# Two-layer dense graph attention network in raw Bass with hand-placed semaphores: layer norm, split float32r products, and a software pipeline of 512-column score chunks over five engines

A Trainium2 kernel in raw Bass, reviewed for correctness before it was run.

## The reference

~~~python
import numpy as np
import jax
import jax.numpy as jnp
def _softmax(x, axis=-1):
    return jax.nn.softmax(x, axis=axis)
def _gelu(x):
    return jax.nn.gelu(x, approximate=True)
def _silu(x):
    return jax.nn.silu(x)
def _sigmoid(x):
    return jax.nn.sigmoid(x)
def _layernorm(x, axis=-1, eps=1e-05):
    m = jnp.mean(x, axis=axis, keepdims=True)
    v = jnp.var(x, axis=axis, keepdims=True)
    return (x - m) / jnp.sqrt(v + eps)
def _scatter_add(tgt, idx, src, axis=0):
    return tgt.at[idx].add(src)
def _segment_sum(src, seg, n):
    return jax.ops.segment_sum(src, seg, n)
kernel_name = 'mk_adj_preln_d1_adj_r2_8e7f77'
def setup_inputs(seed: int=0):
    np.random.seed(seed)
    _w = jnp.asarray
    def _rec_inputs():
        import jax
        import jax.numpy as jnp
        _gk = jax.random.key(seed)
        x = -0.0002928 + 1 * jax.random.normal(jax.random.fold_in(_gk, 1), (4096, 256), jnp.float32)
        _a = jax.random.bernoulli(jax.random.fold_in(_gk, 2), 0.000976562, (4096, 4096))
        _a = jnp.logical_or(_a, jnp.swapaxes(_a, -1, -2))
        _a = jnp.logical_or(_a, jnp.eye(4096, dtype=bool))
        _af = _a.astype(jnp.float32)
        adj = _af
        return (x, adj)
    x, adj = _rec_inputs()
    def _L0_gnn_setup():
        import jax, jax.numpy as jnp
        import numpy as np
        N = 4096
        D = 256
        L = 2
        NEG_SLOPE = 0.01
        def _gat_layer(x, W, adj):
            proj = x @ W
            Wh, Ws = jnp.split(proj, 2, axis=-1)
            scores = Wh @ Ws.T
            a = jax.nn.softmax(scores, axis=-1) * adj
            out = a @ Wh
            out = out + x
            return jax.nn.leaky_relu(out, NEG_SLOPE)
        key = jax.random.key(seed)
        k1, k2, k3 = jax.random.split(key, 3)
        inputs = jax.random.normal(k1, (N, D), dtype=jnp.float32)
        adj = jax.random.randint(k2, (N, N), 0, 2).astype(jnp.float32)
        W_stack = jax.random.normal(k3, (L, D, 2 * D), dtype=jnp.float32) * (1.0 / np.sqrt(D))
        return {'inputs': inputs, 'adj': adj, 'W_stack': W_stack}
    _L0_gnn_all = _L0_gnn_setup()
    _L0_gnn_in = {k: v for k, v in _L0_gnn_all.items() if k in ('W_stack',)}
    del _L0_gnn_all
    return {'x': x, 'adj': adj, 'L0_gnn_W_stack': _L0_gnn_in['W_stack']}
def reference(x, adj, L0_gnn_W_stack):
    import jax
    import jax.numpy as jnp
    def _L0_gnn_ref(inputs, adj, W_stack):
        import jax, jax.numpy as jnp
        import numpy as np
        N = 4096
        D = 256
        L = 2
        NEG_SLOPE = 0.01
        def _gat_layer(x, W, adj):
            proj = x @ W
            Wh, Ws = jnp.split(proj, 2, axis=-1)
            scores = Wh @ Ws.T
            a = jax.nn.softmax(scores, axis=-1) * adj
            out = a @ Wh
            out = out + x
            return jax.nn.leaky_relu(out, NEG_SLOPE)
        x = inputs
        for l in range(W_stack.shape[0]):
            x = _gat_layer(x, W_stack[l], adj)
        return x
    h = jnp.maximum(_layernorm(x, axis=-1), 0.0)
    x = x + _L0_gnn_ref(h, adj, L0_gnn_W_stack)
    return x
_drawn_inputs = setup_inputs
def setup_inputs(seed=0):
    import zlib
    import numpy as np
    out = dict(_drawn_inputs(seed))
    spreads = {}
    factors = {'adj': 4.039, 'L0_gnn_W_stack': 3.695}
    for name, (base, spread) in spreads.items():
        noise = np.random.default_rng([zlib.crc32(name.encode()), seed]).standard_normal(out[name].shape)
        drawn = base * np.exp(spread * noise) if base else spread * noise
        out[name] = jnp.asarray(drawn.astype(out[name].dtype))
    for name, factor in factors.items():
        out[name] = (out[name] * factor).astype(out[name].dtype)
    return out
~~~

## The kernel

A first version; none has passed the check yet.

The kernel normalises x, applies relu, and runs two attention layers while keys and values for all 4096 rows stay in SBUF. The two projections for the scores are folded into one 256×256 weight. Every product but the one that makes this weight uses a high and a low float32r part, to stay close to fp32 at float32r speed. Score chunks move through copy and max, exp, mask, transpose, split and value product, each engine working at a fixed lag. Per-tile residual loads, output stores and feature stores are issued by the sync engine, the stores two steps behind the compute.

~~~python
from contextlib import ExitStack
import concourse.bass as bass
from concourse import mybir
F32 = mybir.dt.float32
F32R = mybir.dt.float32r
ALU = mybir.AluOpType
ACT = mybir.ActivationFunctionType
AX = mybir.AxisListType
P = 128
HI, LO = 0, 1
EPS = 1e-5
SLOPE = 0.01
PRODUCTS = ((HI, HI), (HI, LO), (LO, HI))
def gnn_kernel(nc, x_padded, adj, w_value, w_transposed, out):
    N, D = out.shape
    LAYERS = w_value.shape[0]
    TILES = N // P
    CW = 512
    CHUNKS = N // CW
    STEPS = TILES * CHUNKS
    BLOCKS = CW // P
    KD = D // P
    ROUND = 2 * CHUNKS
    ROUNDS = STEPS // ROUND
    PAIRS = TILES // 2
    LAG_EXP = CHUNKS
    LAG_TRANSPOSE = CHUNKS + 2
    LAG_VALUE = LAG_TRANSPOSE + 1
    LAG_FINISH = LAG_VALUE + 1
    LAG_FEATURE = LAG_FINISH + 2
    TAIL = LAG_FEATURE + 2
    LEAD = 2
    ADJ_SLOTS = 4
    adj_rows = adj.rearrange("(t p) n -> t p n", p=P)
    x_tiles = x_padded.rearrange("(t p) d -> t p d", p=P)
    out_tiles = out.rearrange("(t p) d -> t p d", p=P)
    x_flat = x_padded.rearrange("n d -> (n d)")
    out_flat = out.rearrange("n d -> (n d)")
    feature_dram = nc.dram_tensor("feature_dram", [TILES, P, KD * 2 * P], F32, kind="Internal").ap()
    with ExitStack() as ctx:
        def sb(name, shape, dt=F32):
            return ctx.enter_context(nc.sbuf_tensor(name, shape, dt))
        def ps(name):
            return ctx.enter_context(nc.psum_tensor(name, [P, CW], F32))
        def sem(name):
            return ctx.enter_context(nc.semaphore(name))
        keys = sb("keys", [P, KD, 2, N], F32R)
        values = sb("values", [P, TILES, 2, D], F32R)
        scores = sb("scores", [P, ROUND, CW])
        adj_ring = sb("adj_ring", [P, ADJ_SLOTS, 2 * CW])
        split = sb("split", [P, 4, 2 * CW], F32R)
        query = sb("query", [P, 2, KD, 2, P], F32R)
        staged = sb("staged", [P, 2, KD, 2, P], F32R)
        finished = sb("finished", [P, 2, D])
        residual = sb("residual", [P, D])
        addend = sb("addend", [P, D])
        low_part = sb("low_part", [P, D])
        ident = sb("ident", [P, P])
        chunk_max = sb("chunk_max", [P, 2, CHUNKS])
        neg_max = sb("neg_max", [P, 2])
        chunk_sum = sb("chunk_sum", [P, 2, CHUNKS])
        row_sum = sb("row_sum", [P, 1])
        inv_sum = sb("inv_sum", [P, 1])
        bn = sb("bn", [P, TILES, 6])
        mean = sb("mean", [P, TILES])
        rstd = sb("rstd", [P, TILES])
        var = sb("var", [P, TILES])
        tmp = sb("tmp", [P, TILES])
        x_all = scores[:, :, :].rearrange("p a (b d) -> p (a b) d", d=D)
        wt_raw = adj_ring[:, 0, :].rearrange("p (q d) -> p q d", d=D)
        wv_raw = adj_ring[:, 1, 0:KD * D].rearrange("p (q d) -> p q d", d=D)
        score_weight = split[:, 0, :].rearrange("p (e s d) -> p e s d", e=KD, s=2)
        value_weight = split[:, 1, :].rearrange("p (e s d) -> p e s d", e=KD, s=2)
        def pair_features(slot):
            return split[:, 2 + slot, :].rearrange("p (t e s r) -> p t e s r", t=2, e=KD, s=2)
        score_bank = [ps("score_bank0"), ps("score_bank1")]
        turn_bank = [ps("turn_bank0"), ps("turn_bank1")]
        sum_bank = [ps("sum_bank0"), ps("sum_bank1")]
        feature_bank = [ps("feature_bank0"), ps("feature_bank1")]
        ident_made = sem("ident_made")
        x_loaded = [sem(f"x_loaded{i}") for i in range(4)]
        stats_step = sem("stats_step")
        var_ready = sem("var_ready")
        sqrt_ready = sem("sqrt_ready")
        scaled = sem("scaled")
        weights_loaded = sem("weights_loaded")
        weight_product = sem("weight_product")
        weight_hi = sem("weight_hi")
        weight_lo = sem("weight_lo")
        pair_loaded = [sem("pair_loaded0"), sem("pair_loaded1")]
        key_product = sem("key_product")
        key_hi = sem("key_hi")
        key_lo = sem("key_lo")
        value_product = sem("value_product")
        value_hi = sem("value_hi")
        value_lo = sem("value_lo")
        adj_loaded = [sem(f"adj_loaded{i}") for i in range(ADJ_SLOTS)]
        query_loaded = [sem("query_loaded0"), sem("query_loaded1")]
        residual_loaded = sem("residual_loaded")
        scored = sem("scored")
        copied = sem("copied")
        maxed = sem("maxed")
        expd = sem("expd")
        masked = sem("masked")
        turned = sem("turned")
        split_hi = sem("split_hi")
        split_lo = sem("split_lo")
        summed = sem("summed")
        sum_ready = sem("sum_ready")
        inv_ready = sem("inv_ready")
        low_ready = sem("low_ready")
        finish_step = sem("finish_step")
        h_ready = sem("h_ready")
        h_stored = [sem("h_stored0"), sem("h_stored1")]
        feature_turned = sem("feature_turned")
        feature_hi = sem("feature_hi")
        feature_lo = sem("feature_lo")
        feature_stored = [sem("feature_stored0"), sem("feature_stored1")]
        def inside(k, c, lag):
            if isinstance(k, int):
                return 0 <= ROUND * k + c - lag < STEPS
            assert -ROUND <= c - lag < ROUND
            return True
        def done(layer, k, c, lag):
            return layer * STEPS + k * ROUND + (c - lag + 1)
        def later(k, c, lag, n):
            return not isinstance(k, int) or ROUND * k + c - lag >= n
        def tile(k, c):
            return k * 2 + c // CHUNKS
        def all_steps(eng, step):
            for c in range(ROUND):
                step(0, c)
            with eng.Fori(1, ROUNDS) as k:
                for c in range(ROUND):
                    step(k, c)
            for c in range(TAIL + LEAD):
                step(ROUNDS, c)
        block = ctx.enter_context(nc.Block())
        @block.sync
        def _(sp):
            for i in range(4):
                n = TILES // 4
                sp.dma_start(x_all[:, i * n:(i + 1) * n, :],
                             x_tiles[1 + i * n:1 + (i + 1) * n, :, :].rearrange("t p d -> p t d")
                             ).then_inc(x_loaded[i], 16)
            def store_tile(T, t, b):
                sp.wait_ge(h_ready, T + 1)
                sp.dma_start(out_tiles[bass.ds(t, 1), :, :].rearrange("o p d -> p (o d)"),
                             finished[:, b, :]).then_inc(h_stored[b], 16)
            def store_features(T, t, b):
                sp.wait_ge(feature_lo, T + 1)
                sp.dma_start(feature_dram[bass.ds(t, 1), :, :].rearrange("o p d -> p (o d)"),
                             staged[:, b, :, :, :].rearrange("p e s r -> p (e s r)").bitcast(F32)
                             ).then_inc(feature_stored[b], 16)
            with sp.Fori(0, PAIRS) as k:
                for b in range(2):
                    store_tile(k * 2 + b, k * 2 + b, b)
                    store_features(k * 2 + b, k * 2 + b, b)
            with sp.Fori(0, LAYERS) as layer:
                sp.wait_ge(masked, layer * STEPS)
                sp.dma_start(wt_raw, w_transposed[bass.ds(layer, 1), :, :].rearrange(
                    "o (q p) d -> p (o q) d", p=P)).then_inc(weights_loaded, 16)
                sp.dma_start(wv_raw, w_value[bass.ds(layer, 1), :, :].rearrange(
                    "o (q p) d -> p (o q) d", p=P)).then_inc(weights_loaded, 16)
                def load_adj(k, c, lag):
                    u = (c - lag) % ROUND
                    slot = u // 2 % ADJ_SLOTS
                    cols = slice(u % CHUNKS * CW, (u % CHUNKS + 2) * CW)
                    sp.dma_start(adj_ring[:, slot, :],
                                 adj_rows[bass.ds(tile(k, c - lag), 1), :, cols].rearrange(
                                     "o p n -> p (o n)")).then_inc(adj_loaded[slot], 16)
                def load_query(k, c):
                    b = c // CHUNKS % 2
                    sp.dma_start(query[:, b, :, :, :].rearrange("p e s r -> p (e s r)").bitcast(F32),
                                 feature_dram[bass.ds(tile(k, c), 1), :, :].rearrange(
                                     "o p d -> p (o d)")).then_inc(query_loaded[b], 16)
                with sp.Fori(0, PAIRS // 2) as k:
                    for b in range(2):
                        pair = layer * PAIRS + k * 2 + b
                        for par in range(2):
                            sp.wait_ge(feature_stored[par], (pair + 1) * 16)
                        sp.wait_ge(summed, layer * STEPS)
                        sp.wait_ge(value_product, layer * PAIRS + k * 2)
                        sp.dma_start(
                            split[:, 2 + b, :].bitcast(F32).rearrange("p (t f) -> p t f", t=2),
                            feature_dram[bass.ds(k * 4 + 2 * b, 2), :, :].rearrange("t p f -> p t f")
                        ).then_inc(pair_loaded[b], 16)
                sp.wait_ge(weight_lo, (layer + 1) * 2)
                for c in range(0, 2 * ADJ_SLOTS, 2):
                    load_adj(0, c, 0)
                load_query(0, 0)
                load_query(0, CHUNKS)
                def step(k, c):
                    if (c - LEAD) % 2 == 0 and inside(k, c, LEAD) and later(k, c, LEAD, 2 * ADJ_SLOTS):
                        sp.wait_ge(masked, done(layer, k, c, LEAD + 2 * ADJ_SLOTS - 1))
                        load_adj(k, c, LEAD)
                    if c % CHUNKS == 0 and inside(k, c, 0) and later(k, c, 0, 2 * CHUNKS):
                        sp.wait_ge(scored, done(layer, k, c, CHUNKS + 1))
                        load_query(k, c)
                    lag = LEAD + LAG_FINISH + 1 - CHUNKS
                    if (c - lag) % CHUNKS == 0 and inside(k, c, lag):
                        t = tile(k, c - lag)
                        b = ((c - lag) // CHUNKS) % 2
                        at = sp.snap(t * (P * D))
                        added = sp.snap(layer * (t + 1) * (P * D))
                        sp.wait_ge(h_stored[b], layer * (16 * PAIRS) + k * 16
                                   + 16 * ((c - lag) // ROUND + 1))
                        sp.wait_ge(h_ready, (layer + 1) * TILES + t)
                        sp.dma_start(residual[:, :], out_flat[bass.ds(at, P * D)].rearrange(
                            "(p d) -> p d", p=P)).then_inc(residual_loaded, 16)
                        sp.dma_start(addend[:, :], x_flat[bass.ds(added, P * D)].rearrange(
                            "(p d) -> p d", p=P)).then_inc(residual_loaded, 16)
                    lag = LEAD + CHUNKS - 1 + LAG_FINISH
                    if (c - lag) % CHUNKS == 0 and inside(k, c, lag):
                        t = tile(k, c - lag)
                        store_tile((layer + 1) * TILES + t, t, ((c - lag) // CHUNKS) % 2)
                    lag = LEAD + CHUNKS - 1 + LAG_FEATURE
                    if (c - lag) % CHUNKS == 0 and inside(k, c, lag):
                        t = tile(k, c - lag)
                        store_features((layer + 1) * TILES + t, t, ((c - lag) // CHUNKS) % 2)
                all_steps(sp, step)
            for b in range(2):
                sp.wait_ge(h_stored[b], (LAYERS + 1) * PAIRS * 16)
                sp.wait_ge(feature_stored[b], (LAYERS + 1) * PAIRS * 16)
        @block.tensor
        def _(pe):
            def turn_features(T, b):
                pe.wait_ge(h_ready, T + 1)
                pe.wait_ge(feature_lo, T - 1 if not isinstance(T, int) or T > 0 else 0)
                for e in range(KD):
                    last = nc.tensor.transpose(feature_bank[b][:, e * P:(e + 1) * P],
                                               finished[:, b, e * P:(e + 1) * P], ident[:, :])
                last.then_inc(feature_turned, 1)
            pe.wait_ge(ident_made, 2)
            for b in range(2):
                turn_features(b, b)
            with pe.Fori(1, PAIRS) as k:
                for b in range(2):
                    turn_features(k * 2 + b, b)
            with pe.Fori(0, LAYERS) as layer:
                pe.wait_ge(weights_loaded, (layer + 1) * 32)
                pe.wait_ge(h_ready, (layer + 1) * TILES)
                for e in range(KD):
                    for q in range(KD):
                        last = nc.tensor.matmul(sum_bank[0][:, e * D:(e + 1) * D],
                                                wt_raw[:, KD + q, e * P:(e + 1) * P], wt_raw[:, q, :],
                                                start=(q == 0), stop=(q == KD - 1))
                last.then_inc(weight_product, 1)
                with pe.Fori(0, PAIRS // 2) as k:
                    pe.wait_ge(weight_lo, (layer + 1) * 2)
                    for b in range(2):
                        pe.wait_ge(pair_loaded[b], layer * (8 * PAIRS) + (k + 1) * 16)
                        h = pair_features(b)
                        pe.wait_ge(key_lo, layer * PAIRS + k * 2)
                        for d in range(KD):
                            for e in range(KD):
                                for i, (a, m) in enumerate(PRODUCTS):
                                    last = nc.tensor.matmul(
                                        score_bank[b][:, d * 2 * P:(d + 1) * 2 * P],
                                        score_weight[:, e, a, d * P:(d + 1) * P], h[:, :, e, m, :],
                                        start=(e == 0 and i == 0), stop=(e == KD - 1 and i == 2))
                        last.then_inc(key_product, 1)
                        pe.wait_ge(value_lo, layer * PAIRS + k * 2)
                        for t in range(2):
                            for e in range(KD):
                                for i, (a, m) in enumerate(PRODUCTS):
                                    last = nc.tensor.matmul(
                                        turn_bank[b][:, t * D:(t + 1) * D],
                                        h[:, t, e, a, :], value_weight[:, e, m, :],
                                        start=(e == 0 and i == 0), stop=(e == KD - 1 and i == 2))
                        last.then_inc(value_product, 1)
                pe.wait_ge(key_lo, (layer + 1) * PAIRS)
                pe.wait_ge(value_lo, (layer + 1) * PAIRS)
                def score(k, c):
                    b = (c // CHUNKS) % 2
                    if c % CHUNKS == 0:
                        pe.wait_ge(query_loaded[b], layer * (16 * PAIRS) + k * 16 + 16)
                    if later(k, c, 0, 2):
                        pe.wait_ge(copied, done(layer, k, c, 2))
                    col = (c % CHUNKS) * CW
                    for e in range(KD):
                        for i, (a, m) in enumerate(PRODUCTS):
                            last = nc.tensor.matmul(score_bank[c % 2][:, :], query[:, b, e, a, :],
                                                    keys[:, e, m, col:col + CW],
                                                    start=(e == 0 and i == 0), stop=(e == KD - 1 and i == 2))
                    last.then_inc(scored, 1)
                def turn(k, c):
                    u = (c - LAG_TRANSPOSE) % ROUND
                    pe.wait_ge(masked, done(layer, k, c, LAG_TRANSPOSE))
                    if later(k, c, LAG_TRANSPOSE, 2):
                        pe.wait_ge(split_lo, done(layer, k, c, LAG_TRANSPOSE + 2))
                    for j in range(BLOCKS):
                        last = nc.tensor.transpose(turn_bank[u % 2][:, j * P:(j + 1) * P],
                                                   scores[:, u, j * P:(j + 1) * P], ident[:, :])
                    last.then_inc(turned, 1)
                def times_values(k, c):
                    u = (c - LAG_VALUE) % ROUND
                    t = u // CHUNKS
                    first, end = u % CHUNKS == 0, u % CHUNKS == CHUNKS - 1
                    pe.wait_ge(split_lo, done(layer, k, c, LAG_VALUE))
                    if first and later(k, c, LAG_VALUE, ROUND):
                        pe.wait_ge(h_ready, (layer + 1) * TILES + tile(k, c - LAG_VALUE) - 1)
                    for j in range(BLOCKS):
                        row = (u % CHUNKS) * BLOCKS + j
                        nc.tensor.matmul(sum_bank[t][:, :], split[:, u % 4, j * P:(j + 1) * P],
                                         values[:, row, :, :].rearrange("p s d -> p (s d)"),
                                         start=(first and j == 0), stop=False)
                        last = nc.tensor.matmul(sum_bank[t][:, 0:D],
                                                split[:, u % 4, CW + j * P:CW + (j + 1) * P],
                                                values[:, row, HI, :],
                                                start=False, stop=(end and j == BLOCKS - 1))
                    last.then_inc(summed, 1)
                def step(k, c):
                    if inside(k, c, 0):
                        score(k, c)
                    if inside(k, c, LAG_TRANSPOSE):
                        turn(k, c)
                    if inside(k, c, LAG_VALUE):
                        times_values(k, c)
                    lag = CHUNKS - 1 + LAG_FEATURE
                    if (c - lag) % CHUNKS == 0 and inside(k, c, lag):
                        turn_features((layer + 1) * TILES + tile(k, c - lag), ((c - lag) // CHUNKS) % 2)
                all_steps(pe, step)
        @block.vector
        def _(dve):
            def split_features(b, T):
                dve.wait_ge(feature_hi, T + 1)
                nc.vector.tensor_tensor(
                    staged[:, b, :, LO, :],
                    feature_bank[b][:, 0:D].rearrange("p (e r) -> p e r", e=KD),
                    staged[:, b, :, HI, :].bitcast(F32), ALU.subtract).then_inc(feature_lo, 1)
            for i in range(4):
                dve.wait_ge(x_loaded[i], 16)
                with dve.Fori(i * (TILES // 4), (i + 1) * (TILES // 4)) as t:
                    last = nc.vector.bn_stats(bn[:, bass.ds(t, 1), :].rearrange("p o s -> p (o s)"),
                                              x_all[:, bass.ds(t, 1), :].rearrange("p o d -> p (o d)"))
                    last.then_inc(stats_step, 1)
            n = [TILES]
            def link(instruction):
                n[0] += 1
                instruction.then_inc(stats_step, 1)
                dve.wait_ge(stats_step, n[0])
            dve.wait_ge(stats_step, TILES)
            link(nc.vector.tensor_tensor(mean[:, :], bn[:, :, 1], bn[:, :, 4], ALU.add))
            link(nc.vector.tensor_tensor(tmp[:, :], bn[:, :, 1], bn[:, :, 4], ALU.subtract))
            link(nc.vector.tensor_tensor(var[:, :], bn[:, :, 2], bn[:, :, 5], ALU.add))
            link(nc.vector.tensor_tensor(tmp[:, :], tmp[:, :], tmp[:, :], ALU.mult))
            link(nc.vector.tensor_scalar(mean[:, :], mean[:, :], 0.5, None, ALU.mult))
            link(nc.vector.tensor_scalar(var[:, :], var[:, :], 1.0 / D, EPS, ALU.mult, ALU.add))
            link(nc.vector.scalar_tensor_tensor(out=var[:, :], in0=tmp[:, :], scalar=0.25, in1=var[:, :],
                                                op0=ALU.mult, op1=ALU.add))
            link(nc.vector.reciprocal(rstd[:, :], var[:, :]))
            nc.vector.tensor_scalar(rstd[:, :], rstd[:, :], 1.0, None, ALU.mult).then_inc(var_ready, 1)
            dve.wait_ge(sqrt_ready, 1)
            link(nc.vector.tensor_tensor(tmp[:, :], rstd[:, :], rstd[:, :], ALU.mult))
            link(nc.vector.tensor_tensor(tmp[:, :], tmp[:, :], var[:, :], ALU.mult))
            link(nc.vector.tensor_scalar(tmp[:, :], tmp[:, :], -0.5, 1.5, ALU.mult, ALU.add))
            link(nc.vector.tensor_tensor(rstd[:, :], rstd[:, :], tmp[:, :], ALU.mult))
            def scale_tile(k, b):
                dve.wait_ge(h_stored[b], k * 16)
                dve.wait_ge(feature_turned, k * 2 + b - 1 if b else k * 2)
                nc.vector.tensor_scalar(finished[:, b, :],
                                        x_all[:, bass.ds(k * 2 + b, 1), :].rearrange("p o d -> p (o d)"),
                                        mean[:, bass.ds(k * 2 + b, 1)], rstd[:, bass.ds(k * 2 + b, 1)],
                                        ALU.subtract, ALU.mult).then_inc(scaled, 1)
            with dve.Fori(0, PAIRS) as k:
                for b in range(2):
                    scale_tile(k, b)
                for b in range(2):
                    split_features(b, k * 2 + b)
            with dve.Fori(0, LAYERS) as layer:
                dve.wait_ge(weight_hi, layer * 2 + 1)
                nc.vector.tensor_tensor(value_weight[:, :, LO, :], wv_raw,
                                        value_weight[:, :, HI, :].bitcast(F32),
                                        ALU.subtract).then_inc(weight_lo, 1)
                dve.wait_ge(weight_hi, layer * 2 + 2)
                nc.vector.tensor_tensor(score_weight[:, :, LO, :],
                                        sum_bank[0][:, :].rearrange("p (e d) -> p e d", e=KD),
                                        score_weight[:, :, HI, :].bitcast(F32),
                                        ALU.subtract).then_inc(weight_lo, 1)
                with dve.Fori(0, PAIRS // 2) as k:
                    for b in range(2):
                        dve.wait_ge(key_hi, layer * PAIRS + k * 2 + (b + 1))
                        cols = bass.ds((k * 2 + b) * 2 * P, 2 * P)
                        nc.vector.tensor_tensor(keys[:, :, LO, cols],
                                                score_bank[b][:, :].rearrange("p (d r) -> p d r", d=KD),
                                                keys[:, :, HI, cols].bitcast(F32),
                                                ALU.subtract).then_inc(key_lo, 1)
                        dve.wait_ge(value_hi, layer * PAIRS + k * 2 + (b + 1))
                        rows = bass.ds((k * 2 + b) * 2, 2)
                        nc.vector.tensor_tensor(values[:, rows, LO, :],
                                                turn_bank[b][:, :].rearrange("p (t d) -> p t d", t=2),
                                                values[:, rows, HI, :].bitcast(F32),
                                                ALU.subtract).then_inc(value_lo, 1)
                def copy(k, c):
                    t = (c // CHUNKS) % 2
                    dve.wait_ge(scored, done(layer, k, c, 0))
                    nc.vector.tensor_scalar(scores[:, c, :], score_bank[c % 2][:, :], 1.0, None, ALU.mult,
                                            ALU.max, accum_out=chunk_max[:, t, c % CHUNKS:c % CHUNKS + 1]
                                            ).then_inc(copied, 1)
                    if c % CHUNKS == CHUNKS - 1:
                        dve.wait_ge(copied, done(layer, k, c, 0))
                        nc.vector.tensor_reduce(neg_max[:, t:t + 1], chunk_max[:, t, :], AX.X, ALU.max,
                                                negate=True).then_inc(maxed, 1)
                def split_turned(k, c):
                    u = (c - LAG_TRANSPOSE) % ROUND
                    dve.wait_ge(split_hi, done(layer, k, c, LAG_TRANSPOSE))
                    nc.vector.tensor_tensor(split[:, u % 4, CW:2 * CW], turn_bank[u % 2][:, :],
                                            split[:, u % 4, 0:CW].bitcast(F32),
                                            ALU.subtract).then_inc(split_lo, 1)
                def invert_sum(k, c, lag):
                    b = ((c - lag) // CHUNKS) % 2
                    T = layer * TILES + tile(k, c - lag)
                    dve.wait_ge(expd, done(layer, k, c, lag - CHUNKS + 1))
                    dve.wait_ge(low_ready, T)
                    nc.vector.tensor_reduce(row_sum[:, :], chunk_sum[:, b, :], AX.X, ALU.add
                                            ).then_inc(sum_ready, 1)
                    dve.wait_ge(sum_ready, T + 1)
                    nc.vector.reciprocal(inv_sum[:, :], row_sum[:, :]).then_inc(inv_ready, 1)
                def finish(k, c, lag):
                    b = ((c - lag) // CHUNKS) % 2
                    t = tile(k, c - lag)
                    T = layer * TILES + t
                    dve.wait_ge(low_ready, T + 1)
                    dve.wait_ge(h_stored[b], (layer + 1) * (16 * PAIRS) + k * 16 + 16 * ((c - lag) // ROUND))
                    nc.vector.scalar_tensor_tensor(out=finished[:, b, :], in0=sum_bank[b][:, 0:D],
                                                   scalar=inv_sum[:, :], in1=low_part[:, :],
                                                   op0=ALU.mult, op1=ALU.add).then_inc(finish_step, 1)
                    dve.wait_ge(residual_loaded, (T + 1) * 32)
                    dve.wait_ge(finish_step, T * 3 + 1)
                    nc.vector.tensor_tensor(finished[:, b, :], finished[:, b, :], residual[:, :],
                                            ALU.add).then_inc(finish_step, 1)
                    dve.wait_ge(finish_step, T * 3 + 2)
                    nc.vector.scalar_tensor_tensor(out=finished[:, b, :], in0=finished[:, b, :],
                                                   scalar=SLOPE, in1=finished[:, b, :],
                                                   op0=ALU.mult, op1=ALU.max).then_inc(finish_step, 1)
                    dve.wait_ge(finish_step, T * 3 + 3)
                    nc.vector.tensor_tensor(finished[:, b, :], finished[:, b, :], addend[:, :],
                                            ALU.add).then_inc(h_ready, 1)
                def step(k, c):
                    if inside(k, c, 0):
                        copy(k, c)
                    if inside(k, c, LAG_TRANSPOSE):
                        split_turned(k, c)
                    lag = CHUNKS - 1 + LAG_FINISH
                    if (c + 1 - lag) % CHUNKS == 0 and inside(k, c + 1, lag):
                        invert_sum(k, c + 1, lag)
                    if (c - lag) % CHUNKS == 0 and inside(k, c, lag):
                        finish(k, c, lag)
                    lag = CHUNKS - 1 + LAG_FEATURE
                    if (c - lag) % CHUNKS == 0 and inside(k, c, lag):
                        split_features(((c - lag) // CHUNKS) % 2, (layer + 1) * TILES + tile(k, c - lag))
                all_steps(dve, step)
        @block.scalar
        def _(act):
            def split_features(b, T, before):
                act.wait_ge(feature_turned, T + 1)
                act.wait_ge(feature_stored[b], before)
                nc.scalar.activation(staged[:, b, :, HI, :],
                                     feature_bank[b][:, 0:D].rearrange("p (e r) -> p e r", e=KD),
                                     ACT.Copy).then_inc(feature_hi, 1)
            act.wait_ge(var_ready, 1)
            nc.scalar.activation(rstd[:, :], rstd[:, :], ACT.Sqrt).then_inc(sqrt_ready, 1)
            nc.scalar.preload_act_table(ACT.Exp)
            with act.Fori(0, PAIRS) as k:
                for b in range(2):
                    act.wait_ge(scaled, k * 2 + (b + 1))
                    nc.scalar.activation(finished[:, b, :], finished[:, b, :], ACT.Relu).then_inc(h_ready, 1)
                for b in range(2):
                    split_features(b, k * 2 + b, k * 16)
            with act.Fori(0, LAYERS) as layer:
                act.wait_ge(weight_product, layer + 1)
                nc.scalar.activation(value_weight[:, :, HI, :], wv_raw, ACT.Copy).then_inc(weight_hi, 1)
                nc.scalar.activation(score_weight[:, :, HI, :],
                                     sum_bank[0][:, :].rearrange("p (e d) -> p e d", e=KD),
                                     ACT.Copy).then_inc(weight_hi, 1)
                with act.Fori(0, PAIRS // 2) as k:
                    for b in range(2):
                        act.wait_ge(key_product, layer * PAIRS + k * 2 + (b + 1))
                        nc.scalar.activation(keys[:, :, HI, bass.ds((k * 2 + b) * 2 * P, 2 * P)],
                                             score_bank[b][:, :].rearrange("p (d r) -> p d r", d=KD),
                                             ACT.Copy).then_inc(key_hi, 1)
                        act.wait_ge(value_product, layer * PAIRS + k * 2 + (b + 1))
                        nc.scalar.activation(values[:, bass.ds((k * 2 + b) * 2, 2), HI, :],
                                             turn_bank[b][:, :].rearrange("p (t d) -> p t d", t=2),
                                             ACT.Copy).then_inc(value_hi, 1)
                def exponentials(k, c):
                    u = (c - LAG_EXP) % ROUND
                    t = u // CHUNKS
                    if u % CHUNKS == 0:
                        act.wait_ge(maxed, layer * TILES + tile(k, c - LAG_EXP) + 1)
                    nc.scalar.activation(scores[:, u, :], scores[:, u, :], ACT.Exp, bias=neg_max[:, t:t + 1],
                                         accum_out=chunk_sum[:, t, u % CHUNKS:u % CHUNKS + 1]
                                         ).then_inc(expd, 1)
                def split_turned(k, c):
                    u = (c - LAG_TRANSPOSE) % ROUND
                    act.wait_ge(turned, done(layer, k, c, LAG_TRANSPOSE))
                    if later(k, c, LAG_TRANSPOSE, 4):
                        act.wait_ge(summed, done(layer, k, c, LAG_TRANSPOSE + 4))
                    nc.scalar.activation(split[:, u % 4, 0:CW], turn_bank[u % 2][:, :], ACT.Copy
                                         ).then_inc(split_hi, 1)
                def scale_low(k, c, lag):
                    b = ((c - lag) // CHUNKS) % 2
                    T = layer * TILES + tile(k, c - lag)
                    act.wait_ge(summed, done(layer, k, c, LAG_FINISH))
                    act.wait_ge(inv_ready, T + 1)
                    act.wait_ge(finish_step, T * 3)
                    nc.scalar.activation(low_part[:, :], sum_bank[b][:, D:2 * D], ACT.Copy,
                                         scale=inv_sum[:, :]).then_inc(low_ready, 1)
                def step(k, c):
                    if inside(k, c, LAG_EXP):
                        exponentials(k, c)
                    if inside(k, c, LAG_TRANSPOSE):
                        split_turned(k, c)
                    lag = CHUNKS - 1 + LAG_FINISH
                    if (c - lag) % CHUNKS == 0 and inside(k, c, lag):
                        scale_low(k, c, lag)
                    lag = CHUNKS - 1 + LAG_FEATURE
                    if (c - lag) % CHUNKS == 0 and inside(k, c, lag):
                        split_features(((c - lag) // CHUNKS) % 2, (layer + 1) * TILES + tile(k, c - lag),
                                       (layer + 1) * (16 * PAIRS) + k * 16 + 16 * ((c - lag) // ROUND))
                all_steps(act, step)
        @block.gpsimd
        def _(pool):
            nc.gpsimd.memset(ident[:, :], 0.0).then_inc(ident_made, 1)
            pool.wait_ge(ident_made, 1)
            nc.gpsimd.affine_select(out=ident[:, :], in_=ident[:, :], compare_op=ALU.not_equal, fill=1.0,
                                    base=0, pattern=[[-1, P]], channel_multiplier=1).then_inc(ident_made, 1)
            with pool.Fori(0, LAYERS) as layer:
                def step(k, c):
                    if not inside(k, c, LAG_EXP):
                        return
                    u = (c - LAG_EXP) % ROUND
                    slot = (u // 2) % ADJ_SLOTS
                    pool.wait_ge(expd, done(layer, k, c, LAG_EXP))
                    if u % 2 == 0:
                        pool.wait_ge(adj_loaded[slot], layer * (32 * ROUNDS) + k * 32
                                     + 16 * ((c - LAG_EXP) // (2 * ADJ_SLOTS) + 1))
                    half = (u % 2) * CW
                    nc.gpsimd.tensor_tensor(scores[:, u, :], scores[:, u, :],
                                            adj_ring[:, slot, half:half + CW], ALU.mult).then_inc(masked, 1)
                all_steps(pool, step)
def kernel(x, adj, L0_gnn_W_stack):
    import numpy as np
    import concourse.bacc as bacc
    from concourse.bass_utils import run_bass_kernel_spmd
    x, adj, w = (np.asarray(a) for a in (x, adj, L0_gnn_W_stack))
    d = x.shape[1]
    arrays = {
        "x_padded": np.ascontiguousarray(np.concatenate([np.zeros((P, d), x.dtype), x])),
        "adj": np.ascontiguousarray(adj),
        "w_value": np.ascontiguousarray(w[:, :, 0:d]),
        "w_transposed": np.ascontiguousarray(w.transpose(0, 2, 1)),
    }
    nc = bacc.Bacc("TRN2", target_bir_lowering=False, num_devices=1)
    ins = [nc.dram_tensor(n, a.shape, mybir.dt.from_np(a.dtype), kind="ExternalInput").ap()
           for n, a in arrays.items()]
    out = nc.dram_tensor("out", x.shape, mybir.dt.from_np(x.dtype), kind="ExternalOutput").ap()
    gnn_kernel(nc, *ins, out)
    result = run_bass_kernel_spmd(nc, [arrays], core_ids=[0])
    return result.results[0]["out"]
~~~

## The check

The check is the build for the chip, then a run in the instruction-level simulator with its race detector on. The run must end, and the outputs must be finite and agree with the reference within bounds. The ways it can end:

A. it passes
B. a data race: two accesses to the same memory (SBUF, PSUM or DRAM) that nothing orders, a PSUM bank conflict among them
C. a semaphore race: a wait that different increments can meet, or an increment or clear that is not ordered with a wait and can change what the wait sees
D. deadlock or hang: instructions wait on each other for ever, whether the build finds the cycle, the simulator stops, or the run times out
E. NaN or inf turns up in an output or on the way
F. wrong values: finite, but they differ from the reference by more than the check allows
G. a read of memory that was never written or still holds another tile's data, or an access out of bounds
H. the build refuses the kernel: no space, an operand or instruction that the hardware rules do not allow, or a check of the builder such as low-precision accumulation
I. the chip stops the program with an error

## The review, before the run

Constants: TILES 32, CHUNKS 8, STEPS 256, ROUND 16, LAG_EXP 8, LAG_TRANSPOSE 10, LAG_FINISH 12, LEAD 2. Below, g = 16k + c is an engine's global step.

**Checked and found sound**
- Space: the SBUF tensors add up to about 211.9 KB of the roughly 213 KB (208 KiB) usable per partition. PSUM uses eight tensors of one bank each. About 49 semaphores are used.
- Opening phase: `scale_tile` waits for `h_stored[b]` and `feature_turned` before rewriting `finished`. `turn_features` waits `feature_lo` T-1, so its bank is free. ACT waits `feature_stored[b]` before refilling `staged`.
- Layer norm: the bn_stats halves combine correctly, every dependent DVE op is linked by `stats_step`, and the Newton step follows `sqrt_ready`.
- Layer preamble: `adj_ring` slots 0 and 1 hold weights until `weight_lo`. `split[2+b]` is reloaded only after `value_product` reaches 2k. `key_lo` and `value_lo` guard the PSUM banks.
- Algebra: `sum_bank[0]` holds Ws·Whᵀ, which is the lhsT the keys need. Paired accumulation groups in one bank run one after the other, so the second start flag does no harm.
- Adjacency ring: a reload at s = g-2 waits `masked` ≥ s-6, and the pool's count is 16·(s//8+1). Both are right.
- Shared counters: the two increments on `weights_loaded` and `residual_loaded` are awaited as full multiples of 32. The other DMA semaphores have one transfer in flight per slot.
- Loop edges: the assert in `inside` sees at least -16 at every guarded call, and the tail of 18 steps covers lag 23.

**Least trusted: the sync engine's residual block**
The sync engine issues its waits and DMAs in one stream, so their order in `step` matters. The residual lag is `LEAD + LAG_FINISH + 1 - CHUNKS` = 7. Tile t's residual is therefore handled at sync step 8t+7. There the code does `sp.wait_ge(h_ready, (layer + 1) * TILES + t)`, which requires `finish` of tile t-1 because `residual` and `addend` have a single buffer each.

DVE runs `finish` for tile t-1 at lag 19, which is step 8(t-1)+19 = 8t+11.

For layer 0 and t = 1:
1. Sync is at (k=0, c=15) and waits for `h_ready` ≥ 33. The opening phase leaves it at 32, so tile 0 must finish.
2. DVE finishes tile 0 at (k=1, c=3), which is g = 19. It must first run `copy` at g = 16, which waits `scored` ≥ 17.
3. PE's `score` at (1, 0) waits `query_loaded[0]` ≥ 32. Only `load_query(0, 0)` has incremented it, so it holds 16.
4. The next `load_query` into that slot is at sync step (1, 0), directly after the blocked wait.

The cycle is sync → DVE → PE → sync. Only the queries of tiles 0 and 1 are preloaded, so nothing breaks it. Sync does reach step 15: at c=14 it needs `masked` ≥ 6, which tile 0's exponentials and masks provide, and t=0 needs only `h_ready` ≥ 32.

PE is then held at step 16. ACT stops when it needs `turned` 8, because PE issues that transpose at step 17. The pool runs dry after that. A residual lag of 13 would place the wait after the query load and after the finish it names.

**Other risks**
- The build could object first. `layer * (t + 1)` multiplies two loop registers, `sp.snap` receives a plain integer when k is an int, and float32r operands are filled by DMA through `.bitcast(F32)`.
- No race was found up to the blocked step. PE waits for the copy of step g-2 before reusing a score bank, and ACT's in-place exp follows `maxed`.
- Numerics look adequate: the dropped low·low term is tiny even against scores with a spread near 100.

Chances: A 3%, B 4%, C 2%, D 74%, E 1%, F 2%, G 1%, H 12%, I 1%.

Forecast: D

## The result

The version deadlocked.

~~~text
DeadlockException: Deadlock detected!
simulate(): machine quiescent with 7 timeline(s) still parked — deadlock:
  core 0 I-1741: parked on SemWait { wait: SyncWait { sync_type: semaphore, id: 128, ant_name: Some("scored"), wait_mode: sem_ge_reg, wait_value: None, wait_reg: Some("DVE_tmp_1738") }, receive_overhead_ns: 7 }
  core 0 I-1743: parked on DeviceAcquire { device: Engine { engine: DVE, component: WAIT_STAGE }, role: OTHER, parts: DeviceParts { mask: 65535, mode: 0 } }
  core 0 I-193: parked on SemWait { wait: SyncWait { sync_type: semaphore, id: 141, ant_name: Some("h_ready"), wait_mode: sem_ge_reg, wait_value: None, wait_reg: Some("SP_tmp_190") }, receive_overhead_ns: 0 }
  core 0 I-2221: parked on SemWait { wait: SyncWait { sync_type: semaphore, id: 133, ant_name: Some("turned"), wait_mode: sem_ge_reg, wait_value: None, wait_reg: Some("Activation_tmp_2217") }, receive_overhead_ns: 4 }
  core 0 I-2543: parked on SemWait { wait: SyncWait { sync_type: semaphore, id: 131, ant_name: Some("expd"), wait_mode: sem_ge_reg, wait_value: None, wait_reg: Some("Pool_tmp_2540") }, receive_overhead_ns: 35 }
  core 0 I-2545: parked on DeviceAcquire { device: Engine { engine: Pool, component: WAIT_STAGE }, role: OTHER, parts: DeviceParts { mask: 65535, mode: 0 } }
  core 0 I-753: parked on SemWait { wait: SyncWait { sync_type: semaphore, id: 125, ant_name: Some("query_loaded0"), wait_mode: sem_ge_reg, wait_value: None, wait_reg: Some("PE_tmp_749") }, receive_overhead_ns: 12 }
  Core 0: PE waits for SP, SP waits for DVE, DVE waits for PE.
  The program has branches, so an instruction said to be still to come may never run.
  Core 0: PE is stuck at I-753 (RegisterAlu, just before kernel.py:283): query_loaded0 (Sem125) is 16 and must be >= 32. SP I-163 (DMACopy, kernel.py:174) adds 16 on each pass of its loop, and SP is stuck in that loop at I-193; 1 more instruction would add to it.
  Core 0: SP is stuck at I-193 (DMACopy, kernel.py:209): h_ready (Sem141) is 32 and must be >= 33. DVE I-1812 (TensorTensor, kernel.py:438) would add 1, but comes 27 instructions after I-1741, where DVE is stuck; 3 more instructions would add to it.
  Core 0: DVE is stuck at I-1741 (TensorScalarPtr, kernel.py:398): scored (Sem128) is 16 and must be >= 17. PE I-527 (Matmult, kernel.py:283) adds 1 on each pass of its loop, and PE is stuck in that loop at I-753; 31 more instructions would add to it.
[cut]
~~~

## The repair

A later version passed the same check. Against the failing version:

~~~diff
--- before.py
+++ after.py
@@ -34,8 +34,6 @@
     adj_rows = adj.rearrange("(t p) n -> t p n", p=P)
     x_tiles = x_padded.rearrange("(t p) d -> t p d", p=P)
     out_tiles = out.rearrange("(t p) d -> t p d", p=P)
-    x_flat = x_padded.rearrange("n d -> (n d)")
-    out_flat = out.rearrange("n d -> (n d)")
     feature_dram = nc.dram_tensor("feature_dram", [TILES, P, KD * 2 * P], F32, kind="Internal").ap()
     with ExitStack() as ctx:
         def sb(name, shape, dt=F32):
@@ -197,19 +195,19 @@
                     if c % CHUNKS == 0 and inside(k, c, 0) and later(k, c, 0, 2 * CHUNKS):
                         sp.wait_ge(scored, done(layer, k, c, CHUNKS + 1))
                         load_query(k, c)
-                    lag = LEAD + LAG_FINISH + 1 - CHUNKS
+                    lag = LEAD + LAG_FINISH
                     if (c - lag) % CHUNKS == 0 and inside(k, c, lag):
                         t = tile(k, c - lag)
                         b = ((c - lag) // CHUNKS) % 2
-                        at = sp.snap(t * (P * D))
-                        added = sp.snap(layer * (t + 1) * (P * D))
+                        tiles_before = (layer + 1) * TILES + t
+                        sp.to_reg(tiles_before)
                         sp.wait_ge(h_stored[b], layer * (16 * PAIRS) + k * 16
                                    + 16 * ((c - lag) // ROUND + 1))
-                        sp.wait_ge(h_ready, (layer + 1) * TILES + t)
-                        sp.dma_start(residual[:, :], out_flat[bass.ds(at, P * D)].rearrange(
-                            "(p d) -> p d", p=P)).then_inc(residual_loaded, 16)
-                        sp.dma_start(addend[:, :], x_flat[bass.ds(added, P * D)].rearrange(
-                            "(p d) -> p d", p=P)).then_inc(residual_loaded, 16)
+                        sp.wait_ge(h_ready, tiles_before)
+                        sp.dma_start(residual[:, :], out_tiles[bass.ds(t, 1), :, :].rearrange(
+                            "o p d -> p (o d)")).then_inc(residual_loaded, 16)
+                        sp.dma_start(addend[:, :], x_tiles[bass.ds(layer * (t + 1), 1), :, :].rearrange(
+                            "o p d -> p (o d)")).then_inc(residual_loaded, 16)
                     lag = LEAD + CHUNKS - 1 + LAG_FINISH
                     if (c - lag) % CHUNKS == 0 and inside(k, c, lag):
                         t = tile(k, c - lag)
~~~

## Which parts matter

Each of these was run through the same check:

- only the part of the repair at lines 200 to 200 (from `lag = LEAD + LAG_FINISH + 1 - CHUNKS`) of the failing version: passed the check
- only the part of the repair at lines 204 to 212 (from `at = sp.snap(t * (P * D))`) of the failing version: deadlocked, as before

## Why

**The fault.** The sync engine waits for a tile to finish before it has issued the query load that this finish depends on. One line sets the place of that wait:

`lag = LEAD + LAG_FINISH + 1 - CHUNKS`

With LEAD 2, LAG_FINISH 12 and CHUNKS 8 this is 7, so tile t's residual is handled at sync step 8t+7 (steps counted as 16k + c within a layer). `residual` and `addend` each have one buffer. The block therefore waits for tile t-1 to be done with them:

`sp.wait_ge(h_ready, (layer + 1) * TILES + t)`

DVE raises `h_ready` in `finish`, whose lag is `CHUNKS - 1 + LAG_FINISH` = 19. For tile t-1 that is step 8(t-1)+19 = 8t+11, four steps after the step at which sync asks for it. Sync issues no later load while it waits.

**Code order on each engine, layer 0.**
- Sync: the residual wait of tile 1 is at step 15 (k=0, c=15). The next `load_query` into slot 0 is at step 16 (k=1, c=0).
- PE: `score` at step 16 comes before every later score. It waits `query_loaded[0]` ≥ 0 + 16 + 16 = 32.
- DVE: `copy` at step 16 comes before tile 0's `finish` at step 19. It waits `scored` ≥ 17.

**How the message comes about.** The opening phase leaves `h_ready` at 32. Tile 0's residual at step 7 needs only 32 and passes. Tile 1's needs 33, which is "h_ready (Sem141) is 32 and must be >= 33".

The preloads `load_query(0, 0)` and `load_query(0, CHUNKS)` put 16 on each query semaphore and cover tiles 0 and 1 only. PE therefore stops at "query_loaded0 (Sem125) is 16 and must be >= 32". It has scored 16 chunks, so DVE stops at "scored (Sem128) is 16 and must be >= 17".

The cycle closes as the tool states: "PE waits for SP, SP waits for DVE, DVE waits for PE." ACT, parked on `turned`, is starved by PE, and the pool, parked on `expd`, is starved by ACT; neither is part of the cycle the tool names.

**What repairs it.** The line `lag = LEAD + LAG_FINISH` makes the lag 14. Tile t's residual is now handled at sync step 8t+14. That is after the query load at step 8t+8 and after DVE's step 8t+11. For tile 1 this is step 22, and the finish of tile 0 at step 19 needs no query loaded after step 16. `finish` of tile t itself is at 8t+19 and still waits for `residual_loaded` before it reads either buffer.

The run of this line alone passed, so it is the whole cure. It does not merely silence the check: both waits remain, with the same thresholds per tile, and the single buffers are guarded as before. Only their place in sync's stream moved.

**What has nothing to do with it.** The part that replaces `sp.snap` and the flat views by `sp.to_reg(tiles_before)`, `out_tiles` and `x_tiles` deadlocked as before when run alone. The line-200 run passed without it, and without the removal of `x_flat` and `out_flat`.

**What is not settled.** Which other lags would pass is not shown. The lag of 13 that the review names also falls after both steps, but is not run. The tool text is cut, and the part shown does not print the values on which ACT and the pool wait.

## On a chip

The kernel would hang on a chip too: the cycle lies in the order of the kernel's own waits, and the Trainium skill ("Trainium Architecture — The Big Picture") says the engines run separate instruction streams that synchronise only through semaphores. Its page "Debugging Trainium Hangs" lists an unsatisfiable set of semaphore waits as a cause of hangs and describes such a run ending in an execution timeout. No run on a chip is shown.

## The review in hindsight

The review was right in letter and cause. The deciding step was to set the step of the wait beside the step of the event it waits for: "Tile t's residual is therefore handled at sync step 8t+7", against `finish` of tile t-1 at 8t+11. It then followed the dependence to the query load that stands behind the blocked wait. Its three values, 33 against 32 on `h_ready`, 32 against 16 on `query_loaded[0]`, and `scored` ≥ 17, are those the tool printed.

One side remark is off by one: "ACT stops when it needs `turned` 8, because PE issues that transpose at step 17". PE calls `score` before `turn`, so blocking in `score` at step 16 also withholds that step's transpose, of chunk 16 - 10 = 6. `turned` therefore stays at 6, and ACT's `split_turned` at step 16 already waits for `done` = 7. The order of the calls in PE's `step` shows this. It does not touch the cycle.

The build objections it kept open, such as the product of two loop registers, did not come true: the version was built and simulated.

## What to carry to other kernels

In a pipeline with hand-placed lags, write each wait of a load or store engine as a step number beside the step at which the awaited increment is issued. Above all if the wait comes first, list what that engine still has to issue behind it, and check whether the awaited event needs any of it. Preloads can hide such a cycle for the first tiles, so work out the first trip that goes beyond them. A single-buffered operand deserves this check first, since its reuse wait ties a prefetch to the end of the previous tile.
